# A change to a kernel

A Trainium2 kernel in raw Bass. Each change is traced through the code before it is run; then its result is given, and at the end why.

## The reference

~~~python
import numpy as np
import jax
import jax.numpy as jnp
def _softmax(x, axis=-1):
    return jax.nn.softmax(x, axis=axis)
def _gelu(x):
    return jax.nn.gelu(x, approximate=True)
def _silu(x):
    return jax.nn.silu(x)
def _sigmoid(x):
    return jax.nn.sigmoid(x)
def _layernorm(x, axis=-1, eps=1e-05):
    m = jnp.mean(x, axis=axis, keepdims=True)
    v = jnp.var(x, axis=axis, keepdims=True)
    return (x - m) / jnp.sqrt(v + eps)
def _scatter_add(tgt, idx, src, axis=0):
    return tgt.at[idx].add(src)
def _segment_sum(src, seg, n):
    return jax.ops.segment_sum(src, seg, n)
kernel_name = 'mk_rec_standalone_d1_rec_r8_6679c5'
def setup_inputs(seed: int=0):
    np.random.seed(seed)
    _w = jnp.asarray
    def _rec_inputs():
        import jax
        import jax.numpy as jnp
        _rk = jax.random.key(seed)
        r_x = 0.00021031 + 1.00007 * jax.random.normal(jax.random.fold_in(_rk, 1), (2048, 64, 128), jnp.float32)
        return r_x
    r_x = _rec_inputs()
    def _L0_rec_setup():
        import jax, jax.numpy as jnp
        import numpy as np
        NUM_FEATURES = 64
        _IU, _JU = np.triu_indices(NUM_FEATURES, k=1)
        key = jax.random.key(seed)
        x = jax.random.normal(key, (512, NUM_FEATURES, 128), dtype=jnp.float32)
        return {'x': x}
    _L0_rec_all = _L0_rec_setup()
    _L0_rec_in = {k: v for k, v in _L0_rec_all.items() if k in ()}
    del _L0_rec_all
    return {'r_x': r_x}
def reference(r_x):
    import jax
    import jax.numpy as jnp
    def _L0_rec_ref(x):
        import jax, jax.numpy as jnp
        import numpy as np
        NUM_FEATURES = 64
        _IU, _JU = np.triu_indices(NUM_FEATURES, k=1)
        gram = jnp.einsum('bfd,bgd->bfg', x, x)
        return gram[:, _IU, _JU]
    y = _L0_rec_ref(r_x)
    return y
_drawn_inputs = setup_inputs
def setup_inputs(seed=0):
    import zlib
    import numpy as np
    out = dict(_drawn_inputs(seed))
    spreads = {}
    factors = {}
    for name, (base, spread) in spreads.items():
        noise = np.random.default_rng([zlib.crc32(name.encode()), seed]).standard_normal(out[name].shape)
        drawn = base * np.exp(spread * noise) if base else spread * noise
        out[name] = jnp.asarray(drawn.astype(out[name].dtype))
    for name, factor in factors.items():
        out[name] = (out[name] * factor).astype(out[name].dtype)
    return out
~~~

## The kernel

This version passes the check below.

~~~python
def build(nc, x, out):
    import concourse.mybir as mybir
    from contextlib import ExitStack
    fp32 = mybir.dt.float32
    ALU = mybir.AluOpType
    P = 128
    BLK = 32
    B, F, D = x.shape
    NOUT = out.shape[1]
    HF = F // 2
    FPP = 8
    UB = P * FPP // F
    TH = FPP // 2
    UNITS = B // UB
    PAIRS = UB // 2
    GU = BLK // PAIRS
    GROUPS = UNITS // GU
    SG = 4
    SU = SG * GU
    STORES = GROUPS // SG
    XS, TS, XTS, QS = 8, 4, 8, 2
    BODY = QS * SU
    TURNS = UNITS // BODY
    BG = BODY // GU
    assert BODY % XS == BODY % XTS == 0 and UNITS == TURNS * BODY
    N0 = sum(F - 1 - i for i in range(HF))
    N1 = NOUT - N0
    UPPER = [(0, i, 2) for i in range(0, HF - 2, 2)] + [(0, HF - 2, 1), (0, HF - 1, 1)]
    LOWER = [(1, i, 2) for i in range(0, HF - 2, 2)] + [(1, HF - 2, 1)]
    BOTH = [piece for pair in zip(UPPER, LOWER) for piece in pair] + [UPPER[-1]]
    NP = len(BOTH)
    STORE_AT = 7
    x_units = x.rearrange("(u b) (g t) d -> u (b g) (t d)", b=UB, t=FPP)
    out_stores = out.rearrange("(s g b h) n -> s h b g n", g=SG, b=BLK, h=2)
    with ExitStack() as ctx:
        def sb(name, shape):
            return ctx.enter_context(nc.sbuf_tensor(name, shape, fp32))
        def sem(name):
            return ctx.enter_context(nc.semaphore(name))
        x_sb = sb("x_sb", [P, XS, FPP * D])
        xt_sb = sb("xt_sb", [P, XTS, UB * F])
        square = sb("square", [P, QS, SG, HF * F])
        upper = sb("upper", [P, QS, SG, N0])
        lower = sb("lower", [P, QS, SG, N1])
        ident = sb("ident", [P, P])
        xt_ps = ctx.enter_context(nc.psum_tensor("xt_ps", [P, TS, TH, P], fp32))
        gram_ps = ctx.enter_context(nc.psum_tensor("gram_ps", [P, BLK, F], fp32))
        ident_zeroed = sem("ident_zeroed")
        ident_ready = sem("ident_ready")
        loaded = [sem(f"loaded{s}") for s in range(XS)]
        transposed = sem("transposed")
        moved = sem("moved")
        grams = sem("grams")
        swapped = sem("swapped")
        packed = sem("packed")
        packed_early = sem("packed_early")
        packed_final = sem("packed_final")
        packed_final_low = sem("packed_final_low")
        stored = [sem(f"stored{s}") for s in range(QS)]
        block = ctx.enter_context(nc.Block())
        def known(turn):
            return isinstance(turn, int)
        def turns(eng, body):
            body(0)
            with eng.Fori(1, TURNS) as turn:
                body(turn)
        def store_half(eng, turn, s, g0, g1, half):
            p0, rows, cols = ((0, upper, slice(0, N0)), (HF, lower, slice(N0, NOUT)))[half]
            for h in range(2):
                q0 = h * F + p0
                eng.dma_start(out_stores[turn * QS + s, h, :, g0:g1, cols],
                              rows[q0:q0 + BLK, s, g0:g1, :]).then_inc(stored[s], 16)
        def pack(eng, copy, done, before, s, g0, g1, pieces, apart):
            for n, (half, i, count) in enumerate(pieces):
                rows, j0 = ((upper, 0), (lower, HF))[half]
                if before is not None:
                    eng.wait_ge(done, before + n - apart + 1)
                elif n >= apart:
                    eng.wait_ge(done, n - apart + 1)
                width = F - 1 - j0 - i
                at = sum(F - 1 - j0 - r for r in range(i))
                start = i * F + j0 + i + 1
                if count == 1:
                    src = square[:, s, g0:g1, start:start + width]
                    dst = rows[:, s, g0:g1, at:at + width]
                else:
                    src = square[:, s, g0:g1, start:start + 2 * (F + 1)].rearrange(
                        "p a (r j) -> p a r j", r=2)[:, :, :, 0:width]
                    dst = rows[:, s, g0:g1, at:at + 2 * width].rearrange("p a (r j) -> p a r j", r=2)
                copy(dst, src).then_inc(done, 1)
        @block.gpsimd
        def _(pool):
            nc.gpsimd.memset(ident[:, :], 0.0).then_inc(ident_zeroed, 1)
            pool.wait_ge(ident_zeroed, 1)
            nc.gpsimd.affine_select(out=ident[:, :], in_=ident[:, :], compare_op=ALU.not_equal, fill=1.0,
                                    base=0, pattern=[[-1, P]], channel_multiplier=1).then_inc(ident_ready, 1)
            def pack_store(turn, s):
                pool.wait_ge(swapped, (turn * QS + s + 1) * SG)
                if turn > 0:
                    pool.wait_ge(stored[s], turn * 64)
                before = None if turn == 0 and s == 0 else (turn * QS + s) * NP
                pack(pool, nc.gpsimd.tensor_copy, packed, before, s, 0, SG, BOTH, 2)
            for n in range(STORES - 1):
                pack_store(n // QS, n % QS)
        @block.sync
        def _(sp):
            def store(turn, s):
                sp.wait_ge(packed, (turn * QS + s + 1) * NP)
                for half in range(2):
                    store_half(sp, turn, s, 0, SG, half)
            def body(turn):
                for k in range(BODY):
                    if not (known(turn) and k < XS):
                        sp.wait_ge(transposed, 2 * (turn * BODY + k - XS + 1))
                    sp.dma_start(x_sb[:, k % XS, :], x_units[turn * BODY + k]).then_inc(loaded[k % XS], 16)
                    if k % SU == STORE_AT and not (known(turn) and turn == 0):
                        store(turn - 1, k // SU)
            turns(sp, body)
            t, s = TURNS - 1, QS - 1
            store(t, s - 1)
            sp.wait_ge(packed_early, NP)
            for half in range(2):
                store_half(sp, t, s, 0, SG - 1, half)
            sp.wait_ge(packed_final_low, len(LOWER))
            store_half(sp, t, s, SG - 1, SG, 1)
            sp.wait_ge(packed_final, len(UPPER))
            store_half(sp, t, s, SG - 1, SG, 0)
            for s in range(QS):
                sp.wait_ge(stored[s], 64 * (TURNS + (s == QS - 1)))
        @block.tensor
        def _(pe):
            def transpose_unit(turn, k):
                pe.wait_ge(loaded[k % XS], 16 * (turn * (BODY // XS) + k // XS + 1))
                for half in range(2):
                    k2 = 2 * k + half
                    if not (known(turn) and turn * 2 * BODY + k2 < TS):
                        pe.wait_ge(moved, turn * 2 * BODY + k2 - TS + 1)
                    for t in range(TH):
                        c = (half * TH + t) * D
                        last = nc.tensor.transpose(xt_ps[:, k2 % TS, t, :], x_sb[:, k % XS, c:c + D], ident[:, :])
                    last.then_inc(transposed, 1)
            def gram_unit(turn, k):
                pe.wait_ge(moved, 2 * (turn * BODY + k + 1))
                if k % GU == 0 and not (known(turn) and turn * BODY + k == 0):
                    pe.wait_ge(swapped, turn * BG + k // GU)
                for m in range(PAIRS):
                    for h in range(2):
                        xb = xt_sb[:, k % XTS, (2 * m + h) * F:(2 * m + h + 1) * F]
                        last = nc.tensor.matmul(gram_ps[h * F:(h + 1) * F, k % GU * PAIRS + m, :], xb, xb,
                                                start=True, stop=True)
                last.then_inc(grams, 1)
            def group(turn, g, final=False):
                if g + 1 < BG:
                    for u in range(GU):
                        transpose_unit(turn, (g + 1) * GU + u)
                elif not final:
                    for u in range(GU):
                        transpose_unit(turn + 1, u)
                for u in range(GU):
                    gram_unit(turn, g * GU + u)
            pe.wait_ge(ident_ready, 1)
            for u in range(GU):
                transpose_unit(0, u)
            for g in range(BG):
                group(0, g)
            with pe.Fori(1, TURNS - 1) as turn:
                for g in range(BG):
                    group(turn, g)
            for g in range(BG):
                group(TURNS - 1, g, final=True)
        @block.scalar
        def _(act):
            def move_half(turn, k, half):
                act.wait_ge(transposed, 2 * (turn * BODY + k) + half + 1)
                if half == 0 and not (known(turn) and turn * BODY + k < XTS):
                    act.wait_ge(grams, turn * BODY + k - XTS + 1)
                dst = xt_sb[:, k % XTS, :].rearrange("d (c t) -> d c t", t=FPP)[:, :, half * TH:(half + 1) * TH]
                nc.scalar.copy(dst, xt_ps[:, (2 * k + half) % TS, :, :].rearrange("d t c -> d c t")).then_inc(moved, 1)
            def body(turn):
                for k in range(BODY):
                    for half in range(2):
                        move_half(turn, k, half)
            turns(act, body)
            t, s = TURNS - 1, QS - 1
            act.wait_ge(swapped, GROUPS - 1)
            act.wait_ge(stored[s], t * 64)
            pack(act, nc.scalar.copy, packed_early, None, s, 0, SG - 1, BOTH, 2)
            act.wait_ge(swapped, GROUPS)
            pack(act, nc.scalar.copy, packed_final_low, None, s, SG - 1, SG, LOWER, 1)
        @block.vector
        def _(dve):
            def swap_group(turn, g):
                dve.wait_ge(grams, (turn * BG + g + 1) * GU)
                s, a = g // SG, g % SG
                if a == 0 and not (known(turn) and turn == 0):
                    dve.wait_ge(packed, (turn * QS + s - QS + 1) * NP)
                nc.vector.transpose(square[:, s, a, :].rearrange("p (i j) -> p j i", j=F),
                                    gram_ps.rearrange("p b j -> p j b")).then_inc(swapped, 1)
            def body(turn):
                for g in range(BG):
                    swap_group(turn, g)
            turns(dve, body)
            dve.wait_ge(swapped, GROUPS)
            dve.wait_ge(stored[QS - 1], (TURNS - 1) * 64)
            pack(dve, nc.vector.tensor_copy, packed_final, None, QS - 1, SG - 1, SG, UPPER, 1)
_IN = "r_x"
def kernel(**inputs):
    import numpy as np
    import concourse.bacc as bacc
    from concourse import mybir
    from concourse.bass_utils import run_bass_kernel_spmd
    a = np.ascontiguousarray(inputs[_IN])
    batches, features, _ = a.shape
    nc = bacc.Bacc("TRN2", target_bir_lowering=False, num_devices=1)
    x = nc.dram_tensor("x", a.shape, mybir.dt.float32, kind="ExternalInput").ap()
    out = nc.dram_tensor("out", (batches, features * (features - 1) // 2), mybir.dt.float32,
                         kind="ExternalOutput").ap()
    build(nc, x, out)
    r = run_bass_kernel_spmd(nc, [{"x": a}], core_ids=[0])
    return r.results[0]["out"]
~~~

## The check

Each version is built for the chip and then run in the instruction-level simulator with its race detector on. The run must end, and the outputs must be finite and agree with the reference within bounds. A version can fail by a data race, a semaphore race, a deadlock, NaN or inf, wrong values, a read of memory that it has not written, or a refusal by the build. The simulator fills memory that was never written with NaN and refuses most reads of bytes that still belong to an earlier tile.

## Change 1, to the kernel above

~~~diff
--- before.py
+++ after.py
@@ -11,6 +11,7 @@
     FPP = 8
     UB = P * FPP // F
     TH = FPP // 2
+    LU = 2
     UNITS = B // UB
     PAIRS = UB // 2
     GU = BLK // PAIRS
@@ -18,11 +19,11 @@
     SG = 4
     SU = SG * GU
     STORES = GROUPS // SG
-    XS, TS, XTS, QS = 8, 4, 8, 2
+    XS, TS, XTS, QS = 4, 4, 8, 2
     BODY = QS * SU
     TURNS = UNITS // BODY
     BG = BODY // GU
-    assert BODY % XS == BODY % XTS == 0 and UNITS == TURNS * BODY
+    assert BODY % (XS * LU) == BODY % XTS == 0 and UNITS == TURNS * BODY
     N0 = sum(F - 1 - i for i in range(HF))
     N1 = NOUT - N0
     UPPER = [(0, i, 2) for i in range(0, HF - 2, 2)] + [(0, HF - 2, 1), (0, HF - 1, 1)]
@@ -30,21 +31,21 @@
     BOTH = [piece for pair in zip(UPPER, LOWER) for piece in pair] + [UPPER[-1]]
     NP = len(BOTH)
     STORE_AT = 7
-    x_units = x.rearrange("(u b) (g t) d -> u (b g) (t d)", b=UB, t=FPP)
+    x_loads = x.rearrange("b f d -> (b f) d").rearrange("(n j p) d -> n p j d", p=P, j=LU * FPP)
     out_stores = out.rearrange("(s g b h) n -> s h b g n", g=SG, b=BLK, h=2)
     with ExitStack() as ctx:
         def sb(name, shape):
             return ctx.enter_context(nc.sbuf_tensor(name, shape, fp32))
         def sem(name):
             return ctx.enter_context(nc.semaphore(name))
-        x_sb = sb("x_sb", [P, XS, FPP * D])
+        x_sb = sb("x_sb", [P, XS, LU * FPP, D])
         xt_sb = sb("xt_sb", [P, XTS, UB * F])
         square = sb("square", [P, QS, SG, HF * F])
         upper = sb("upper", [P, QS, SG, N0])
         lower = sb("lower", [P, QS, SG, N1])
         ident = sb("ident", [P, P])
         xt_ps = ctx.enter_context(nc.psum_tensor("xt_ps", [P, TS, TH, P], fp32))
-        gram_ps = ctx.enter_context(nc.psum_tensor("gram_ps", [P, BLK, F], fp32))
+        gram_ps = ctx.enter_context(nc.psum_tensor("gram_ps", [P, GU, F, PAIRS], fp32))
         ident_zeroed = sem("ident_zeroed")
         ident_ready = sem("ident_ready")
         loaded = [sem(f"loaded{s}") for s in range(XS)]
@@ -110,12 +111,15 @@
                     store_half(sp, turn, s, 0, SG, half)
             def body(turn):
                 for k in range(BODY):
-                    if not (known(turn) and k < XS):
-                        sp.wait_ge(transposed, 2 * (turn * BODY + k - XS + 1))
-                    sp.dma_start(x_sb[:, k % XS, :], x_units[turn * BODY + k]).then_inc(loaded[k % XS], 16)
+                    n, slot = k // LU, k // LU % XS
+                    if k % LU == 0:
+                        if not (known(turn) and n < XS):
+                            sp.wait_ge(transposed, 2 * (turn * BODY + k - (XS - 1) * LU))
+                        sp.dma_start(x_sb[:, slot, :, :], x_loads[turn * (BODY // LU) + n]).then_inc(loaded[slot], 16)
                     if k % SU == STORE_AT and not (known(turn) and turn == 0):
                         store(turn - 1, k // SU)
-            turns(sp, body)
+            for turn in range(TURNS):
+                body(turn)
             t, s = TURNS - 1, QS - 1
             store(t, s - 1)
             sp.wait_ge(packed_early, NP)
@@ -130,14 +134,15 @@
         @block.tensor
         def _(pe):
             def transpose_unit(turn, k):
-                pe.wait_ge(loaded[k % XS], 16 * (turn * (BODY // XS) + k // XS + 1))
+                n, slot = k // LU, k // LU % XS
+                pe.wait_ge(loaded[slot], 16 * (turn * (BODY // LU // XS) + n // XS + 1))
                 for half in range(2):
                     k2 = 2 * k + half
                     if not (known(turn) and turn * 2 * BODY + k2 < TS):
                         pe.wait_ge(moved, turn * 2 * BODY + k2 - TS + 1)
                     for t in range(TH):
-                        c = (half * TH + t) * D
-                        last = nc.tensor.transpose(xt_ps[:, k2 % TS, t, :], x_sb[:, k % XS, c:c + D], ident[:, :])
+                        j = k % LU * FPP + half * TH + t
+                        last = nc.tensor.transpose(xt_ps[:, k2 % TS, t, :], x_sb[:, slot, j, :], ident[:, :])
                     last.then_inc(transposed, 1)
             def gram_unit(turn, k):
                 pe.wait_ge(moved, 2 * (turn * BODY + k + 1))
@@ -146,7 +151,7 @@
                 for m in range(PAIRS):
                     for h in range(2):
                         xb = xt_sb[:, k % XTS, (2 * m + h) * F:(2 * m + h + 1) * F]
-                        last = nc.tensor.matmul(gram_ps[h * F:(h + 1) * F, k % GU * PAIRS + m, :], xb, xb,
+                        last = nc.tensor.matmul(gram_ps[h * F:(h + 1) * F, k % GU, :, m], xb, xb,
                                                 start=True, stop=True)
                 last.then_inc(grams, 1)
             def group(turn, g, final=False):
@@ -174,8 +179,8 @@
                 act.wait_ge(transposed, 2 * (turn * BODY + k) + half + 1)
                 if half == 0 and not (known(turn) and turn * BODY + k < XTS):
                     act.wait_ge(grams, turn * BODY + k - XTS + 1)
-                dst = xt_sb[:, k % XTS, :].rearrange("d (c t) -> d c t", t=FPP)[:, :, half * TH:(half + 1) * TH]
-                nc.scalar.copy(dst, xt_ps[:, (2 * k + half) % TS, :, :].rearrange("d t c -> d c t")).then_inc(moved, 1)
+                nc.scalar.copy(xt_sb[:, k % XTS, half * TH * P:(half + 1) * TH * P],
+                               xt_ps[:, (2 * k + half) % TS, :, :]).then_inc(moved, 1)
             def body(turn):
                 for k in range(BODY):
                     for half in range(2):
@@ -195,7 +200,7 @@
                 if a == 0 and not (known(turn) and turn == 0):
                     dve.wait_ge(packed, (turn * QS + s - QS + 1) * NP)
                 nc.vector.transpose(square[:, s, a, :].rearrange("p (i j) -> p j i", j=F),
-                                    gram_ps.rearrange("p b j -> p j b")).then_inc(swapped, 1)
+                                    gram_ps.rearrange("p u j m -> p j u m")).then_inc(swapped, 1)
             def body(turn):
                 for g in range(BG):
                     swap_group(turn, g)
~~~

### Trace

1. The hunks, in order.
 - Constants: `LU = 2` is added, `XS` goes from 8 to 4, and the assert becomes `BODY % (XS * LU)`.
 - `x_units` becomes `x_loads`, viewed as `n p j d`. `x_sb` becomes `[P, XS, LU * FPP, D]`.
 - `gram_ps` becomes `[P, GU, F, PAIRS]`.
 - SP body: one load per two units, slot `k // LU % XS`, a new wait value on `transposed`, and `turns(sp, body)` replaced by `for turn in range(TURNS): body(turn)`.
 - PE `transpose_unit`: new `loaded[slot]` count and new `x_sb` index.
 - PE `gram_unit`: output `gram_ps[..., k % GU, :, m]`.
 - ACT `move_half`: contiguous destination in `xt_sb` and straight source from `xt_ps`.
 - DVE `swap_group`: source view `p u j m -> p j u m`.

2. Constants. B=2048, F=64, D=128 give UB=16, TH=4, UNITS=128, PAIRS=8, GU=4, GROUPS=32, SU=16, STORES=8, BODY=32, TURNS=4, BG=8. XS*LU=8 divides 32, so the assert holds. `x_sb` is 4*16*128*4 = 32768 bytes per partition; before it was 8*1024*4 = 32768. There is no growth.

3. Does the new layout keep batches in place? `x_loads` has 131072 rows, so n is 0..63, each load holding 16 blocks of 128 rows. A block is two batches of 64 features. Unit k takes j = k%2*8 + half*4 + t, which is rows 1024k + (half*4+t)*128, so it covers batches 16k..16k+15 in order. ACT copies four blocks to columns half*512..half*512+511, so column (half*4+t)*128 + p is batch 2m+h, feature f, with m = half*4+t. `gram_unit` reads `(2 * m + h) * F`, the same numbering. The values agree.

4. PSUM. `gram_ps` is 4*64*8*4 = 8192 bytes, and one u is 64*8*4 = 2048 bytes. A matmul's 64 outputs step by 8 elements inside one bank. `xt_ps` takes another 8192 bytes, so all 16 KiB are used as before. Does `start=True` on the eight m of one bank harm earlier results? The Trainium skill's PSUM page says that such a matmul clears bits, not data, and each gram is a single matmul that accumulates nothing. That question closes.

5. DVE view. The source streams j, then u, then m, with steps 8, 512 and 1; the 32 elements (u, m) for one j are pair indices u*8+m, the old b. The destination stays `[p, 64, 32]` with 2048 elements. Element order matches. Whether the builder accepts a source of shape (64, 4, 8) against (64, 32) is not shown by the printed lines; it remains an unclosed risk of refusal.

6. SP wait value. For k=2n, slot n%4 was last filled by load n-4, units k-8 and k-7. Reuse needs `transposed` at 2*(k-6). The code has `2 * (turn * BODY + k - (XS - 1) * LU)` = 2*(32*turn + k - 6). First trip that waits: k=8 needs 4, meaning units 0 and 1 are done. Last in turn 0: k=30 needs 48, units 0..23. The value is exact when the wait is emitted.

7. When is it emitted? The guard is `if not (known(turn) and n < XS)`, and `known` is `isinstance(turn, int)`. Under the old `turns`, only turn 0 was an int; turns 1..3 came from `eng.Fori`, so `known` was false. Now `for turn in range(TURNS)` hands ints 0, 1, 2, 3 to `body`. The guard has no `turn == 0` term and does not add turn*BODY, so at turns 1, 2 and 3 the loads n=0..3 (k=0, 2, 4, 6) lose their wait.

8. Does anything else on SP order them? The last wait before turn 1 is k=30: `transposed >= 48`. The store in turn 0 is skipped by `turn == 0`, and the store of turn 1 stands at k=7, after all four loads. So SP issues load 15, then straight away loads 16, 17, 18 and 19 into slots 0..3.
 - Slot 0 holds load 12, units 24 and 25; only units 0..23 are known to be transposed.
 - Load 16's write to `x_sb[:, 0, :, :]` is unordered with the PE transposes of units 24 and 25.
 - Slots 1, 2 and 3 stand likewise against units 26..31. Load 19 goes into slot 3, whose load 15 was issued only four DMAs earlier.

9. Could load 15 and load 19 be ordered by sharing the SP queue? The skill's DMA page says that two DMAs through the same engine are not ordered, and that completion is not FIFO per issuing engine. So the two writes to slot 3 also race with each other.

10. Semaphores in that place. PE waits for unit 30 with `loaded[3] >= 16*(0 + 15//4 + 1)` = 64. Load 15 should bring 48 to 64, but load 19 may be in flight and add its own increments, so mixed increments can meet the wait. This is a second fault with the same cause. It follows the memory conflict, since a DMA's increment comes after its data.

11. Middle and last trips. At turn 2, the four loads come after k=30 of turn 1, whose wait was 2*(32+24) = 112, units 0..55; slots 0..3 still hold units 56..63. Turn 3 repeats this. The turn-1 and turn-2 stores at k=7 and k=23 came before and do not cover these units.

12. Remaining guards. The store guard names `turn == 0`, so `store(turn - 1, ...)` behaves properly for ints 1..3. PE's guards include `turn * 2 * BODY` or `turn * BODY`, so int `TURNS - 1` works there. ACT and DVE still use `turns`. PE's `loaded` counts are correct: turn 1, n=0 needs 16*(4+0+1) = 80, the fifth load of slot 0.

13. Weighing. Layout, banks and counts hold. The unrolled SP loop makes `known(turn)` true in later turns and removes the reuse waits on twelve loads. No other wait stands in for them, so unordered writes into `x_sb` against PE reads exist on every schedule. The shared `loaded` increments and possible wrong values are consequences; a refusal of the DVE shape is only possible. The forecast is a data race, first met at load 16 or just after it.

Verdict before the run: it fails with a data race (chance of passing: 4 in 100).

### Result

The version failed with a data race.

~~~text
RaceCondition: Single-core race (core 0)
WRITE(x_sb) without proper synchronization with prior op WRITE(x_sb) that updates loaded0 to 64, but this WRITE only waited on loaded0 >= 48. Both are SDMA packets (numbered per (queue, engine) ring, over the whole run, in the order their producers registered them): prior is packets on HWDGE queue of SP (qSPDynamicHW) engines 0,1,2,3,4,5,6,7,8,9,10,11,12,13,14,15 (#3 on engine 0); current is packets on HWDGE queue of SP (qSPDynamicHW) engines 0,1,2,3,4,5,6,7,8,9,10,11,12,13,14,15 (#4 on engine 0): same ring (engine 0), but no packet from #3 up to (not including) #4 carries DMB or WB, and a bit [cut]
Prior Instruction I-552 :  SP DMACopy wait:S[transposed]>=36 out=[dt.float32@x_sb_set:[[8192, 128], [128, 16], [1, 128]]] in=[dt.float32@x_set+3145728:[[512, 32], [16384, 16], [1, 512]]] queue=qSPDynamicHW mode=Copy oob_is_err=True cce_op=AluOpType.bypass single_packet=False dst_dge_shape=(262144, 4, 512, 16, 1048576, 32, 0, 1) ant_dge_precooked=False  update:S[loaded0]+=16
Current Instruction I-559 :  SP DMACopy out=[dt.float32@x_sb_set:[[8192, 128], [128, 16], [1, 128]]] in=[dt.float32@x_set+4194304:[[512, 32], [16384, 16], [1, 512]]] queue=qSPDynamicHW mode=Copy oob_is_err=True cce_op=AluOpType.bypass single_packet=False dst_dge_shape=(262144, 4, 512, 16, 1048576, 32, 0, 1) ant_dge_precooked=False  update:S[loaded0]+=16
~~~

## Trying a fix

Step 7 found it, with step 8's slot 0: I-552 is load 12, waiting for `transposed>=36`, and I-559 is load 16, printed without a wait. `loaded0` to 64 against `>= 48` is load 12's landing left unobserved. The guard must count loads across turns.

~~~diff
--- before.py
+++ after.py
@@ -114,5 +114,5 @@
                     n, slot = k // LU, k // LU % XS
                     if k % LU == 0:
-                        if not (known(turn) and n < XS):
+                        if not (known(turn) and turn * (BODY // LU) + n < XS):
                             sp.wait_ge(transposed, 2 * (turn * BODY + k - (XS - 1) * LU))
                         sp.dma_start(x_sb[:, slot, :, :], x_loads[turn * (BODY // LU) + n]).then_inc(loaded[slot], 16)
~~~

Only loads 0 to 3 now skip the wait. Load 16 waits for `transposed` at 52, so units 24 and 25 are transposed; PE saw `loaded[0]` at 64 before that. Loads 17 to 19 follow likewise. No space is added, and the waits need only earlier units, so a deadlock is unlikely. The remaining risk is a fault hidden behind load 16, such as the four-dimensional source of the DVE transpose. Chance of passing: 88 in 100.

The patched version passed the check.

The run confirms that the restored waits remove the race, and that the strided `gram_ps` writes and the view `p u j m` pass the check; the patched version was not run on a chip. The patch cures the fault: it adds only the reuse waits that the unrolled loop had lost, and gives up neither the paired loads nor the unrolling. No other guard needs mending.

## Why change 1 failed

A later write in one ring is not ordered after an earlier one: the message says so of its pair, and the Trainium skill's DMA page gives the remedy, a wait on completion. Before the change, every turn after the first came from `eng.Fori`, so its loads waited for PE, which itself had waited for the earlier load. A chip could be harmed too: load 16 can overwrite x before PE has read units 24 and 25 (not run).

The trace in hindsight. The forecast was right. Step 7 decided it, by seeing that an int `turn` with no `turn == 0` term drops the wait; step 8 then found load 16 and the last wait before it, `transposed >= 48`. The message's `loaded0 >= 48` is a different count: the first three loads of slot 0, which PE had seen before it transposed units 16 to 23. Step 9 worked the write pair out for slot 3, while the message names the same kind of pair in slot 0. The patched version settles step 5's doubt about the view `p u j m -> p j u m`, which it still contains, and the strided `gram_ps` layout of step 4 as far as the simulator goes. The mixed `loaded` increments of step 10 are not in the patched version: its restored wait means PE has passed the earlier load's count before the next load to that slot is issued.

To carry over. When a hardware loop is unrolled into a Python loop, re-evaluate every guard that tells the first turn by the type of its loop variable, and check that later turns still emit their buffer-reuse waits.
